# A change to a kernel

A Trainium2 kernel in raw Bass. Each change is traced through the code before it is run; then its result is given, and at the end why.

## The inputs

From the reference program:

~~~python
kernel_name = 'mk_early_fusion_embed_d1_tok_img768_r4_804004'
~~~

The reference program's inputs, by name, type and shape:

~~~text
x: float32 [64, 3, 64, 64]
x_txt: int32 [64, 77]
mask_BS_i1_0: int32 [64, 77]
pos_BS: int32 [64, 77]
mask_BS_i0_1: int32 [64, 77]
itok_BS_0_3: int32 [64, 77]
itok_BS_0_9: int32 [64, 77]
L0_tok_W: float32 [192, 768]
L0_tok_b: float32 [192]
L0_txt_W_word: float32 [30522, 192]
L0_txt_W_type: float32 [2, 192]
L0_txt_W_pos: float32 [128, 192]
L0_txt_W_match_ent: float32 [2, 192]
L0_txt_W_sf_ent: float32 [4, 192]
L0_txt_W_match_tok: float32 [2, 192]
L0_txt_W_sf_tok: float32 [4, 192]
L0_txt_W_etype: float32 [10, 192]
L0_txt_W_atype_ent: float32 [2, 192]
L0_txt_W_amatch: float32 [4, 192]
L0_txt_ln_gamma: float32 [192]
L0_txt_ln_beta: float32 [192]
L0_attn_w_qkv: float32 [192, 768]
L0_attn_temp: float32 [12, 1]
L0_attn_w_out: float32 [768, 192]
L0_attn_b_out: float32 [192]
L0_ffn_P: float32 [8, 192, 16]
L0_ffn_C: float32 [8, 64, 16]
L0_ffn_W1: float32 [8, 64, 16, 32]
L0_ffn_b1: float32 [8, 64, 32]
L0_ffn_W2: float32 [8, 64, 32, 16]
L0_ffn_b2: float32 [8, 64, 16]
L0_ffn_G1: float32 [128, 64]
L0_ffn_g1b: float32 [64]
L0_ffn_G2: float32 [64, 192]
L0_ffn_g2b: float32 [192]
~~~

## The kernel

This version passes the check below. Parts that the changes do not touch are left out, as marked.

~~~python
from contextlib import ExitStack
import numpy as np
import concourse.bass as bass
from concourse import mybir
from concourse.alu_op_type import AluOpType as ALU
ACT = mybir.ActivationFunctionType
AX = mybir.AxisListType
F32 = mybir.dt.float32
BF16 = mybir.dt.bfloat16
I32 = mybir.dt.int32
B = 64
NI, NT = 16, 77
N = NI + NT
TOK = B * N
D = 192
# ... lines 16 to 24 left out
CH = INNER // 128
UB = 4
UT = UB * N
ST = 124
SUB = UT // ST
UNITS = B // UB
S, R, M, H, G = 8, 16, 64, 32, 64
E = S * M
TN = 496
# ... lines 34 to 36 left out
PAIRS = S // 2
# ... lines 38 to 45 left out
LATE = 28200
ARENA = 38840
CHOSEN = 3.0e38
EPS_TXT, EPS_LN = 1e-12, 1e-5
# ... lines 50 to 52 left out
RING = 7
# ... lines 54 to 70 left out
def wait(eng, sem, value):
    if isinstance(value, int) and value <= 0:
        return
    eng.wait_ge(sem, value)
def dve_gated(tile, duo, piece=1):
    before = sum(d < duo for d in DVE_DUOS)
# ... lines 77 to 79 left out
    before = sum(1 if d in POOL_DUOS else 2 for d in range(duo))
# ... lines 81 to 100 left out
def build(nc, t):
    with ExitStack() as ctx:
        def sem(name):
            return ctx.enter_context(nc.semaphore(name))
        def sb(name, shape, dt=F32):
            return ctx.enter_context(nc.sbuf_tensor(name, shape, dt))
# ... lines 107 to 115 left out
        b2p = sb("b2_pad", [128, PAIRS, 32])
# ... lines 117 to 136 left out
        ring = ctx.enter_context(nc.psum_tensor("ring", [128, RING, 512], F32))
        code_bank = ctx.enter_context(nc.psum_tensor("code", [128, 512], F32))
        pair0, pair1 = ring[:, 0:2], ring[:, 2:4]
        banks = [ring[:, 4], ring[:, 5], ring[:, 6], code_bank]
# ... lines 141 to 177 left out
        cl = Carver(LATE)
        w1h = cl(128, [3, 2048], BF16)
        b1h = cl(32, [3, 512], BF16)
        wq = cl(DH2, [2, INNER])
        wout = cl(128, [CH, D])
        cl_weights_end = cl.at
        bout = cl(ST, [D])
# ... lines 185 to 191 stand in the diff
        wv = c2(128, [CH, UT])
# ... lines 193 to 203 stand in the diff
            xT[k] = c2(DH2, [2, UT])
        x0 = c2(ST, [SUB, D])
        xr = c2(ST, [SUB, D])
        xb = c2(ST, [SUB, D])
        norm_tiles("A")
        w2pi = c2(128, [CH, UT])
        n2 = c2(128, [CH, UB])
        n2m = c2(128, [CH, UB])
        inv = c2(128, [CH, UB])
        lsel = c2(128, [UB, CH, 32])
        lg = c2(128, [N])
        nmax = c2(128, [1])
# ... lines 216 to 224 stand in the diff
        dots = c2(128, [CH, UB])
        dsc = c2(128, [CH, UB])
        dmi = c2(128, [CH, UB])
        natt = c2(128, [CH, UB])
        attention_end = c2.at
        mh2 = c2(ST, [SUB])
        norm_tiles("G")
        h1 = c2(ST, [SUB, D])
        zf = c2(128, [UT])
        zr = c2(128, [UT])
        zh = c2(128, [3, UT], BF16)
        sc = c2(ST, [SUB, S, M + 8])
# ... lines 237 to 245 left out
        gr = c2(ST, [SUB, S])
        rt = c2(SUB * S, [ST])
        ct = Carver(LATE, LATE + 3 * 1024 + 3 * 256)
        gh = ct(128, [4, UT])
        bt = ct(128, [UT])
# ... lines 251 to 298 left out
        s_st = {k: sem(f"stats_{k}") for k in "AG"}
        s_mv = {k: sem(f"moments_{k}") for k in "AG"}
# ... lines 301 to 306 stand in the diff
        s_wp = sem("w_product")
        s_wv, s_wsq = sem("w_copied"), sem("w_squared")
        s_nm, s_inv, s_L = sem("norms_floored"), sem("norms_inverted"), sem("head_weights")
        s_lg, s_lt, s_lm, s_pe = sem("logits"), sem("logits_tempered"), sem("logits_max"), sem("logits_exp")
# ... lines 311 to 317 stand in the diff
        s_o, s_hp, s_h1, s_h1d = sem("attended"), sem("out_product"), sem("h1_ready"), sem("h1_stored")
        s_z, s_zf, s_z1, s_zr, s_z2, s_z3, s_zd = (sem("z_product"), sem("z_copied"), sem("z_part1"), sem("z_rest"),
                                                   sem("z_part2"), sem("z_part3"), sem("z_stored"))
        s_sp, s_sc, s_v8, s_v4, s_mr = (sem("scores"), sem("scores_copied"), sem("top8"), sem("top4"),
                                        sem("chosen_marked"))
        s_sd, s_se, s_gu, s_gs, s_gr = (sem("scores_shifted"), sem("scores_exp"), sem("gates_raw"),
                                        sem("top4_summed"), sem("gate_scales_made"))
        s_vd, s_vx = sem("top4_shifted"), sem("top4_exp")
        s_rp, s_rt, s_rd = sem("gate_scales_transposed"), sem("gate_scales_copied"), sem("gate_scales_stored")
        s_gt, s_gc, s_gd = sem("gates_transposed"), sem("gates_copied"), sem("gates_stored")
# ... lines 328 to 335 left out
        def wait_apart(eng, *waits):
            held = [(sm, v if isinstance(v, int) else eng.to_reg(v)) for sm, v in waits]
            if any(not isinstance(v, int) for _, v in held):
                eng.wait_ge(s_const, 1)
            for sm, v in held:
                wait(eng, sm, v)
        def duo_banks(duo):
            low = bank_of((duo, 0))
            assert duo not in WRAPS
            return ring[:, low:low + 2, 0:TN]
# ... lines 346 to 352 stand in the diff
        h0_u = h0.rearrange("(u s p) d -> u p s d", s=SUB, p=ST)
        h1_u = h1d.rearrange("(u s p) d -> u p s d", s=SUB, p=ST)
# ... lines 355 to 365 left out
        s_bp, s_bt, s_bd, s_bl = (sem("bias_product"), sem("bias_copied"), sem("bias_stored"),
# ... lines 367 to 376 left out
        def has(u):
            return not isinstance(u, int) or 0 <= u < UNITS
# ... lines 379 to 387 left out
        def _(sp):
# ... lines 389 to 433 left out
            for a in range(2):
                for e in range(EB):
                    for g in range(EB):
                        rows = slice(64 * a + 16 * e, 64 * a + 16 * e + 16)
# ... lines 438 to 451 left out
            def store_codes(u):
                wait_apart(sp, (s_z3, u + 1))
                for p in range(3):
                    sp.dma_start(zq[p, :, bass.ds(u * UT, UT)], zh[:, p]).then_inc(s_zd, 16)
            def store_gates(u):
                wait_apart(sp, (s_gc, SUB * (u + 1)))
                sp.dma_start(gq_w[:, :, bass.ds(u * UT, UT)], gh).then_inc(s_gd, 16)
            def store_bias(u):
                wait_apart(sp, (s_bt, u + 1))
                sp.dma_start(bq[:, bass.ds(u * UT, UT)], bt).then_inc(s_bd, 16)
            def store_scales(u):
# ... lines 463 to 481 stand in the diff
                for i in range(6):
                    sp.dma_start(zst[R * i:R * i + R, half],
                                 zq_r[ZP[i], half, :, :, bass.ds(tile * TN, TN)]).then_inc(s_zl[half], 16)
            def load_gates(tile, o):
                for h in range(2):
                    sp.dma_start(gst[64 * h:64 * h + 64, o],
# ... lines 488 to 500 stand in the diff
                sp.dma_start(bias_t, bq[:, bass.ds(tile * TN, TN)]).then_inc(s_bl, 16)
                sp.dma_start(scale_t, rq[:, bass.ds(tile * TN, TN)].unsqueeze(1).to_broadcast([S, R, TN])).then_inc(s_bl, 16)
# ... lines 503 to 535 left out
        def _(pool):
            p_ = nc.gpsimd
# ... lines 538 to 580 left out
                    gather(jj + 2, 1 - k)
            text_rstd(9)
# ... lines 583 to 596 stand in the diff
                p_.tensor_tensor(zr, zf, zh[:, 0], ALU.subtract).then_inc(s_zr, 1)
            def z_part3(u):
                pool.wait_ge(s_z2, u + 1)
                p_.tensor_tensor(zh[:, 2], zr, zh[:, 1], ALU.subtract).then_inc(s_z3, 1)
            def shift(u, s):
                pool.wait_ge(s_v8, SUB * u + s + 1)
                wait(pool, s_se, SUB * (u - 1) + s + 1)
                p_.tensor_tensor(sd[:, s].rearrange("p (a b) -> p a b", a=S), sc[:, s, :, 0:M],
                                 v8[:, s, :, 0:1].to_broadcast([ST, S, M]), ALU.subtract).then_inc(s_sd, 1)
# ... lines 606 to 608 left out
            def attended(u, c):
                if c == 0:
                    pool.wait_ge(s_na, u + 1)
                    pool.wait_ge(s_w2pi, CH * (u + 1))
                o = wpi[:, c].rearrange("p (b n) -> p b n", b=UB)
                p_.tensor_tensor(o, o, natt[:, c].unsqueeze(2).to_broadcast([128, UB, N]), ALU.mult).then_inc(s_o, 1)
            def residual_biased(u):
                pool.wait_ge(s_xr, 16 * (u + 1))
                wait(pool, s_h1, 2 * u)
                p_.tensor_tensor(xb, xr, bout.unsqueeze(1).to_broadcast([ST, SUB, D]), ALU.add).then_inc(s_xb, 1)
# ... lines 619 to 652 stand in the diff
            pool.wait_ge(s_ones, 1)
            pool.wait_ge(s_z3, UNITS)
            p_.memset(y1[G:G + 1], 1.0).then_inc(s_ones, 1)
            def gate_duo(tile, duo):
                quad, block, k, j = parts(duo)
                if duo == first_pool[block // EB]:
                    pool.wait_ge(s_gl[block // EB], 32 * (tile + 1))
# ... lines 660 to 682 left out
        def _(act):
            a_ = nc.scalar
# ... lines 685 to 690 left out
            def mean_off(jj):
                act.wait_ge(s_tneg, jj + 1)
                wait(act, s_tmul, jj - 1)
                for bb in range(4):
                    last = a_.activation(tnorm[:, jj % 2, bb], emb[:, jj % 2, D * bb:D * bb + D], ACT.Identity,
                                         bias=tneg[:, bb:bb + 1])
                last.then_inc(s_xm, 1)
            def b2_placed():
                for o in range(2):
                    rows = slice(64 * o, 64 * o + 64)
# ... lines 701 to 707 left out
            for jj in range(JJ):
# ... lines 709 to 727 left out
                if jj == 8:
# ... lines 729 to 731 left out
                    for g in range(EB):
                        for o in range(2):
                            last = a_.copy(w2o[:, g, o, :, :, 16 * o:16 * o + 16], w2v[:, g, o])
                    last.then_inc(s_w2c, 1)
                if jj == 9:
                    act.wait_ge(s_ws, 1)
                    a_.copy(w1h[:, 1], w1r)
# ... lines 739 to 744 stand in the diff
                    last = a_.activation(xn[k][:, s], src[:, s], ACT.Identity, bias=nb[k][:, s:s + 1],
                                         scale=rs[k][:, s:s + 1])
                last.then_inc(s_xn[k], 1)
            def copy_xT(k, u):
                act.wait_ge(s_tp[k], u + 1)
                a_.copy(xT[k], ring[0:DH2, 4:6, 0:UT]).then_inc(s_xt_[k], 1)
# ... lines 751 to 757 stand in the diff
                                         accum_out=n2[:, c, b:b + 1])
                last.then_inc(s_wsq, 1)
# ... lines 760 to 762 left out
                    stack_bias(p)
            def copy_bias(u):
# ... lines 765 to 801 stand in the diff
                a_.activation(se[:, s], sd[:, s], ACT.Exp).then_inc(s_se, 1)
            def top4_exp(u):
# ... lines 804 to 809 stand in the diff
                    if u == 0:
                        act.wait_ge(s_stack, 16 * 9)
                    wait(act, s_gd, 16 * u)
                    wait(act, s_bp, u)
# ... lines 814 to 871 stand in the diff
                if duo in DVE_DUOS:
                    for k in range(2):
                        act.wait_ge(s_hp1, 2 * (DUOS * tile + duo) + k + 1)
                        product = duo_bank(duo, k)
                        a_.activation(product, product, ACT.Gelu_apprx_tanh).then_inc(s_hid, 1)
# ... lines 877 to 891 left out
            def gelu_out(tile):
                act.wait_ge(s_f1, tile + 1)
                a_.activation(y1[0:G], ring[0:G, bank_of(("f1", 0)), 0:TN], ACT.Gelu_apprx_tanh,
                              bias=g1b[:]).then_inc(s_y1, 1)
# ... lines 896 to 909 left out
        def _(dve):
# ... lines 911 to 948 left out
            def text_step(jj, par):
# ... lines 950 to 969 left out
                for bb in range(4):
                    last = v_.bn_aggr(tmv[:, bb], tst[:, bb])
                last.then_inc(s_tmv, 1)
                dve.wait_ge(s_tmv, jj + 1)
                v_.tensor_scalar(tneg, tmv[:, :, 0], -1.0, None, ALU.mult).then_inc(s_tneg, 1)
# ... lines 975 to 981 stand in the diff
            dve.wait_ge(s_tl, 16 * 2)
            type_set(slice(EARLY, B * NT))
# ... lines 984 to 1001 left out
            v_.tensor_tensor(b1h[:, 2], b1r, b1h[:, 1], ALU.subtract)
# ... lines 1003 to 1010 stand in the diff
            dve.wait_ge(s_c2d, 1)
            dve.wait_ge(s_w2l, 16 * (6 + UB + S))
            def bn_stats(k, u, src):
                for s in range(SUB):
# ... lines 1015 to 1029 stand in the diff
                for g in range(S):
                    last = v_.max(v8[:, s, g], sc[:, s, g, 0:M])
                last.then_inc(s_v8, 1)
# ... lines 1033 to 1040 left out
            def raw(u, s):
                n = SUB * u + s
                dve.wait_ge(s_se, n + 1)
                dve.wait_ge(s_mr, n + 1)
                wait(dve, s_gt, n - SUB + 1)
                v_.scalar_tensor_tensor(out=gu[:, s].rearrange("p (a b) -> p a b", a=S), in0=mr[:, s, :, 0:M],
                                        scalar=CHOSEN, in1=se[:, s].rearrange("p (a b) -> p a b", a=S),
                                        op0=ALU.is_equal, op1=ALU.mult).then_inc(s_gu, 1)
            def top4_shifted(u):
                dve.wait_ge(s_v8, SUB * (u + 1))
                wait(dve, s_vx, u)
                v_.tensor_tensor(vd, v8[:, :, :, 0:4], v8[:, :, :, 0:1].to_broadcast([ST, SUB, S, 4]),
                                 ALU.subtract).then_inc(s_vd, 1)
            def top4_summed(u):
                dve.wait_ge(s_vx, u + 1)
                v_.tensor_reduce(gs, vx, AX.X, ALU.add).then_inc(s_gs, 1)
            def scales_made(u):
                dve.wait_ge(s_gs, u + 1)
                wait(dve, s_rp, u)
                v_.reciprocal(gr, gs).then_inc(s_gr, 1)
            def pi_recip(u):
                dve.wait_ge(s_pe, u + 1)
# ... lines 1063 to 1086 stand in the diff
                v_.tensor_copy(rsc[:, c], pb[:, :, N]).then_inc(s_rsc, 1)
            def attn_dots(u, c):
                dve.wait_ge(s_w2pi, CH * u + c + 1)
                v_.tensor_reduce(dots[:, c], w2pi[:, c].rearrange("p (b n) -> p b n", b=UB), AX.X,
                                 ALU.add).then_inc(s_dt, 1)
            def dots_scaled(u):
                dve.wait_ge(s_dt, CH * (u + 1))
                dve.wait_ge(s_rsc, CH * (u + 1))
                v_.tensor_tensor(dsc, dots, rsc, ALU.mult).then_inc(s_ds, 1)
            def dots_negated(u):
                dve.wait_ge(s_ds, u + 1)
                v_.tensor_scalar(dmi, dsc, -1.0, -1.0, ALU.mult, ALU.add).then_inc(s_dm, 1)
            def neg_attn(u):
                dve.wait_ge(s_dm, u + 1)
                v_.reciprocal(natt, dmi).then_inc(s_na, 1)
            def norms_floored(u):
                dve.wait_ge(s_wsq, CH * (u + 1))
                v_.tensor_scalar(n2m, n2, 1e-24, None, ALU.max).then_inc(s_nm, 1)
            def norms_inverted(u):
                dve.wait_ge(s_nm, u + 1)
                v_.reciprocal(inv, n2m).then_inc(s_inv, 1)
            def head_weights(u):
                dve.wait_ge(s_inv, u + 1)
                for b in range(UB):
                    last = v_.tensor_tensor(lsel[:, b, :, 0:HEADS], maskh,
                                            inv[:, :, b:b + 1].to_broadcast([128, CH, HEADS]), ALU.mult)
# ... lines 1113 to 1119 stand in the diff
            def residual(u, half):
                dve.wait_ge(s_hp, 2 * u + half + 1)
                if half == 0:
                    dve.wait_ge(s_xb, u + 1)
                    wait(dve, s_h1d, 16 * u)
                    wait(dve, s_xn["G"], u)
                    v_.tensor_tensor(h1[:, 0:2], banks[3][0:ST, 0:2 * D].rearrange("p (a b) -> p a b", a=2),
                                     xb[:, 0:2], ALU.add).then_inc(s_h1, 1)
                else:
                    v_.tensor_tensor(h1[:, 2], banks[2][0:ST, 0:D], xb[:, 2], ALU.add).then_inc(s_h1, 1)
                    if u == UNITS - 1:
                        v_.memset(zst[96:ZROWS], 1.0).then_inc(s_ones, 1)
            def bn_stats_x0(u):
                dve.wait_ge(s_x0, 16 * (u + 1))
                bn_stats("A", u, x0)
            def bn_stats_h1(u):
# ... lines 1136 to 1217 stand in the diff
                quad, block, k, j = parts(duo)
# ... lines 1219 to 1255 left out
        def _(pe):
# ... lines 1257 to 1288 left out
            def transposes(k, u):
                pe.wait_ge(s_xn[k], u + 1)
                if k == "A":
                    wait(pe, s_gc, SUB * (u - 3) + 2)
                else:
                    pe.wait_ge(s_xt_["A"], min(u + 3, UNITS))
                    wait(pe, s_gc, SUB * (u - 1) + 2)
                for s in range(SUB):
                    for h in range(2):
                        last = t_.transpose(banks[h][0:DH2, ST * s:ST * s + ST], xn[k][:, s, DH2 * h:DH2 * h + DH2],
                                            ident[0:ST, 0:ST])
                last.then_inc(s_tp[k], 1)
# ... lines 1301 to 1358 stand in the diff
                last.then_inc(s_gt, 1)
# ... lines 1360 to 1423 stand in the diff
            pe.wait_ge(s_gc, SUB * UNITS)
            pe.wait_ge(s_stack, 16 * 9)
# ... lines 1426 to 1439 left out
            def hidden(tile, duo):
# ... lines 1441 to 1444 left out
                for p in range(2):
# ... lines 1446 to 1448 left out
                    for q in range(4):
                        mm = t_.matmul(bank[32 * q:32 * q + 32], w1s[:, x + 32 * q:x + 32 * q + 32], zst[:, o, j + p],
                                       start=True, stop=True)
                    mm.then_inc(s_hp1, 1)
            def decode(tile, quad):
# ... lines 1454 to 1459 left out
                for j in range(PAIRS):
                    mm = t_.matmul(code_bank[32 * j:32 * j + 32, 0:TN], w2p[:, chunk(2 * j + o, eb, k)],
# ... lines 1462 to 1513 left out
    rows = [a[n].shape[0] for n, _ in tables]
# ... lines 1515 to 1552 left out
~~~

## The check

Each version is built for the chip and then run in the instruction-level simulator with its race detector on. The run must end, and the outputs must be finite and agree with the reference within bounds. A version can fail by a data race, a semaphore race, a deadlock, NaN or inf, wrong values, a read of memory that it has not written, or a refusal by the build. The simulator fills memory that was never written with NaN and refuses most reads of bytes that still belong to an earlier tile.

## Change 1, to the kernel above

~~~diff
--- before.py
+++ after.py
@@ -185,7 +185,6 @@
         tempc = cl(128, [1])
         maskh = cl(128, [CH, HEADS])
         headsel = cl(128, [CH, 128])
-        unitsel = cl(128, [UB])
         pz = cl(DH2, [2, 128])
         cbd = cl(128, [E])
         c2 = Carver(0, LATE)
@@ -193,11 +192,12 @@
         wsq = c2(128, [CH, UT])
         wpi = c2(128, [CH, UT])
         attended_end = c2.at
-        st, mv, ve, nb, rs, xn, xT = {}, {}, {}, {}, {}, {}, {}
+        st, mv, ve, nm, nb, rs, xn, xT = {}, {}, {}, {}, {}, {}, {}, {}
         def norm_tiles(k):
             st[k] = c2(ST, [SUB, 6])
             mv[k] = c2(ST, [SUB, 2])
             ve[k] = c2(ST, [SUB])
+            nm[k] = c2(ST, [SUB])
             nb[k] = c2(ST, [SUB])
             rs[k] = c2(ST, [SUB])
             xn[k] = c2(ST, [SUB, D])
@@ -216,9 +216,7 @@
         pe_ = c2(128, [N])
         psm = c2(128, [1])
         prc = c2(128, [1])
-        pi = c2(128, [N])
-        pis = c2(128, [UB, N + 1])
-        prs = c2(128, [1])
+        pix = c2(128, [N + 1])
         pss = c2(128, [1])
         pse = c2(128, [1])
         rsc = c2(128, [CH, UB])
@@ -301,6 +299,7 @@
         s_ve = {k: sem(f"var_eps_{k}") for k in "AG"}
         s_nb = {k: sem(f"mean_term_{k}") for k in "AG"}
         s_rs = {k: sem(f"rstd_{k}") for k in "AG"}
+        s_nmean = {k: sem(f"mean_negated_{k}") for k in "AG"}
         s_xn = {k: sem(f"normed_{k}") for k in "AG"}
         s_tp = {k: sem(f"transposed_{k}") for k in "AG"}
         s_xt_ = {k: sem(f"xT_copied_{k}") for k in "AG"}
@@ -311,7 +310,6 @@
         s_pr, s_pi, s_ps, s_pse, s_pix = (sem("pi_recip"), sem("pi_made"), sem("pi_sum"), sem("pi_sum_eps"),
                                           sem("pi_complete"))
         s_pb = sem("pi_spread")
-        s_prs, s_pip = sem("pi_sum_recip"), sem("pi_placed")
         s_wpi, s_rsc = sem("w_pi"), sem("pi_scale_copied")
         s_w2pi = sem("w2_pi")
         s_dt, s_ds, s_dm, s_na = sem("dots_summed"), sem("dots_scaled"), sem("dots_negated"), sem("neg_attn")
@@ -346,7 +344,7 @@
         def duo_bank(duo, k):
             return ring[:, bank_of((duo, k)), 0:TN]
         def gt_bank(s):
-            return (banks[0], banks[1], pair1[:, 1])[s]
+            return banks[s]
         def chunk(s, hb, k):
             return (s * KH + k) * EB + hb
         h0_b = h0.rearrange("(b n) d -> b n d", b=B)
@@ -463,19 +461,21 @@
                 wait_apart(sp, (s_rt, u + 1))
                 sp.dma_start(rq_u[u], rt).then_inc(s_rd, 16)
             def pass_sp(i):
-                n2, n1, u1, u2, u3 = i + 2, i + 1, i - 1, i - 2, i - 3
-                if has(u3):
-                    store_codes(u3)
-                    store_bias(u3)
-                    store_scales(u3)
+                n2, n1, u1, u2, u3, u4 = i + 2, i + 1, i - 1, i - 2, i - 3, i - 4
                 if has(n2):
                     load_x0(n2)
+                if has(u4):
+                    store_scales(u4)
+                if has(u3):
+                    store_gates(u3)
+                if has(u2):
+                    store_codes(u2)
                 if has(u1):
                     store_h1(u1)
                 if has(n1):
                     load_xr(n1)
-                if has(u2):
-                    store_gates(u2)
+                if has(u3):
+                    store_bias(u3)
             for i in range(-2, UNITS + 1):
                 pass_sp(i)
             def load_codes(tile, half):
@@ -488,13 +488,15 @@
                                  gq_r[o, :, :, bass.ds(tile * TN, TN)]).then_inc(s_gl[o], 16)
             sp.wait_ge(s_h1, 2 * UNITS)
             sp.wait_ge(s_zd, 48 * (UNITS - 2))
-            sp.wait_ge(s_gd, 16 * (UNITS - 2))
+            sp.wait_ge(s_gd, 16 * (UNITS - 3))
             load_codes(0, 0)
             load_gates(0, 0)
             pass_sp(UNITS + 1)
             load_codes(0, 1)
             load_gates(0, 1)
             pass_sp(UNITS + 2)
+            pass_sp(UNITS + 3)
+            pass_sp(UNITS + 4)
             stage2_over(sp)
             def load_bias(tile):
                 wait_apart(sp, (s_cb, tile))
@@ -583,14 +585,18 @@
             text_rstd(10)
             stage1_over(pool)
             p_.memset(lsel, 0.0)
-            p_.memset(pis, 0.0)
             p_.memset(mh2, -0.5).then_inc(s_c2, 1)
             pool.wait_ge(s_c2, 7)
             def rstd(k, u, eps):
                 wait_apart(pool, (s_mv[k], u + 1), (s_xn[k], u))
+                p_.tensor_scalar_mul(nm[k], mv[k][:, :, 0], -1.0).then_inc(s_nmean[k], 1)
                 p_.tensor_scalar_add(ve[k], mv[k][:, :, 1], eps).then_inc(s_ve[k], 1)
                 pool.wait_ge(s_ve[k], u + 1)
                 p_.tensor_tensor(rs[k], ve[k], mh2, ALU.pow).then_inc(s_rs[k], 1)
+            def mean_term(k, u):
+                pool.wait_ge(s_nmean[k], u + 1)
+                pool.wait_ge(s_rs[k], u + 1)
+                p_.tensor_tensor(nb[k], nm[k], rs[k], ALU.mult).then_inc(s_nb[k], 1)
             def z_rest(u):
                 pool.wait_ge(s_zf, u + 1)
                 pool.wait_ge(s_z1, u + 1)
@@ -619,34 +625,37 @@
             def pass_pool(i):
                 n2, u0, u1, u2 = i + 2, i, i - 1, i - 2
                 if has(u1):
-                    attended(u1, 0)
-                    attended(u1, 1)
                     attended(u1, 2)
-                if has(u2):
-                    shift(u2, 0)
-                if has(u1):
                     attended(u1, 3)
                     attended(u1, 4)
                     attended(u1, 5)
                 if has(u2):
+                    z_rest(u2)
+                    shift(u2, 0)
                     shift(u2, 1)
-                    shift(u2, 2)
-                    z_rest(u2)
+                    z_part3(u2)
+                if has(n2):
+                    rstd("A", n2, EPS_LN)
                 if has(u0):
                     residual_biased(u0)
                 if has(u1):
                     rstd("G", u1, EPS_LN)
+                    mean_term("G", u1)
                 if has(u0):
                     w2_pi(u0, 0)
+                if has(n2):
+                    mean_term("A", n2)
+                if has(u0):
                     w2_pi(u0, 1)
                     w2_pi(u0, 2)
                     w2_pi(u0, 3)
                     w2_pi(u0, 4)
                     w2_pi(u0, 5)
                 if has(u2):
-                    z_part3(u2)
-                if has(n2):
-                    rstd("A", n2, EPS_LN)
+                    shift(u2, 2)
+                if has(u0):
+                    attended(u0, 0)
+                    attended(u0, 1)
             pool.wait_ge(s_w2l, 16 * (6 + UB + S))
             for i in range(-2, UNITS + 2):
                 pass_pool(i)
@@ -739,6 +748,7 @@
                     a_.copy(b1h[:, 1], b1r).then_inc(s_wc, 1)
             stage1_over(act)
             def norm(k, u, src):
+                act.wait_ge(s_rs[k], u + 1)
                 act.wait_ge(s_nb[k], u + 1)
                 wait(act, s_tp[k], u)
                 for s in range(SUB):
@@ -751,7 +761,7 @@
             def w_copy(u, c):
                 act.wait_ge(s_wp, CH * u + c + 1)
                 wait(act, s_w2pi, CH * (u - 1) + c + 1)
-                src = pair0[:, c % 2, 0:UT]
+                src = ring[:, c % 4, 0:UT]
                 a_.copy(wv[:, c], src).then_inc(s_wv, 1)
                 for b in range(UB):
                     last = a_.activation(wsq[:, c, N * b:N * b + N], src[:, N * b:N * b + N], ACT.Square,
@@ -765,37 +775,31 @@
                 act.wait_ge(s_bp, u + 1)
                 act.wait_ge(s_rp, u + 1)
                 wait(act, s_bd, 16 * u)
-                a_.copy(bt, pair1[:, 0, 0:UT]).then_inc(s_bt, 1)
+                a_.copy(bt, banks[2][:, 0:UT]).then_inc(s_bt, 1)
             def copy_scales(u):
                 act.wait_ge(s_rp, u + 1)
                 wait(act, s_rd, 16 * u)
-                a_.copy(rt, pair1[0:SUB * S, 0, UT:UT + ST]).then_inc(s_rt, 1)
+                a_.copy(rt, banks[2][0:SUB * S, UT:UT + ST]).then_inc(s_rt, 1)
             def z_copy(u):
                 act.wait_ge(s_z, u + 1)
                 wait(act, s_zr, u)
-                a_.copy(zf, pair1[:, 1, 0:UT]).then_inc(s_zf, 1)
+                a_.copy(zf, code_bank[:, 0:UT]).then_inc(s_zf, 1)
             def z_part1(u):
                 act.wait_ge(s_z, u + 1)
                 wait(act, s_zd, 48 * u)
-                a_.copy(zh[:, 0], pair1[:, 1, 0:UT]).then_inc(s_z1, 1)
+                a_.copy(zh[:, 0], code_bank[:, 0:UT]).then_inc(s_z1, 1)
             def z_part2(u):
                 act.wait_ge(s_zr, u + 1)
                 a_.copy(zh[:, 1], zr).then_inc(s_z2, 1)
             def scores_copy(u, s):
-                act.wait_ge(s_sp, SUB * u + s + 1)
+                act.wait_ge(s_sp, SUB * (u + 1))
                 wait(act, s_mr, SUB * (u - 1) + s + 1)
                 wait(act, s_sd, SUB * (u - 1) + s + 1)
-                a_.copy(sc[:, s, :, 0:M], banks[2][0:ST, :].rearrange("p (a b) -> p a b", a=S)).then_inc(s_sc, 1)
+                a_.copy(sc[:, s, :, 0:M].rearrange("p (j a) b -> p j a b", j=PAIRS),
+                        ring[0:ST, 0:PAIRS, 128 * s:128 * s + 128].rearrange("p j (a b) -> p j a b", a=2)).then_inc(s_sc, 1)
             def logits_exp(u):
                 act.wait_ge(s_lm, u + 1)
                 a_.activation(pe_, lg, ACT.Exp, bias=nmax, accum_out=psm).then_inc(s_pe, 1)
-            def pi_placed(u):
-                act.wait_ge(s_pi, u + 1)
-                wait(act, s_pb, CH * u)
-                for b in range(UB):
-                    rows = slice(32 * b, 32 * b + 32)
-                    last = a_.copy(pis[rows, b, 0:N], pi[rows])
-                last.then_inc(s_pip, 1)
             def scores_exp(u, s):
                 act.wait_ge(s_sd, SUB * u + s + 1)
                 wait(act, s_gu, SUB * (u - 1) + s + 1)
@@ -804,6 +808,8 @@
                 act.wait_ge(s_vd, u + 1)
                 wait(act, s_gs, u)
                 a_.activation(vx, vd, ACT.Exp).then_inc(s_vx, 1)
+                if u == UNITS - 1:
+                    a_.activation(psm[0:1], psm[0:1], ACT.Gelu_apprx_tanh)
             def gates_copy(u, s):
                 act.wait_ge(s_gt, SUB * u + s + 1)
                 if s == 0:
@@ -814,58 +820,52 @@
                 a_.copy(gh[:, :, ST * s:ST * s + ST],
                         gt_bank(s)[:, 0:4 * ST].rearrange("p (a b) -> p a b", a=4)).then_inc(s_gc, 1)
             def pass_act(i):
-                n1, u0, u1, u2, u3 = i + 1, i, i - 1, i - 2, i - 3
+                n1, u0, u1, u2, u3, u4 = i + 1, i, i - 1, i - 2, i - 3, i - 4
+                if has(u1):
+                    w_copy(u1, 3)
+                    w_copy(u1, 4)
+                    w_copy(u1, 5)
                 if has(u3):
+                    z_copy(u3)
+                    z_part1(u3)
+                if has(u4):
+                    top4_exp(u4)
+                if has(u3):
+                    scores_copy(u3, 0)
+                    scores_copy(u3, 1)
                     z_part2(u3)
+                    scores_exp(u3, 0)
+                    scores_copy(u3, 2)
+                if has(u1):
+                    logits_exp(u1)
+                if has(u4):
+                    gates_copy(u4, 2)
+                if has(u3):
+                    scores_exp(u3, 1)
+                    gates_copy(u3, 0)
+                    gates_copy(u3, 1)
+                if has(u4):
+                    copy_bias(u4)
+                if has(u2):
+                    norm("G", u2, h1)
+                if has(u0):
+                    copy_xT("A", u0)
+                if has(n1):
+                    norm("A", n1, x0)
                 if has(u0):
                     w_copy(u0, 0)
+                if has(u4):
+                    copy_scales(u4)
+                if has(u0):
                     w_copy(u0, 1)
                 if has(u2):
-                    scores_copy(u2, 0)
+                    copy_xT("G", u2)
+                if has(u3):
+                    scores_exp(u3, 2)
                 if has(u0):
                     w_copy(u0, 2)
-                    w_copy(u0, 3)
-                if has(u2):
-                    scores_copy(u2, 1)
-                    scores_exp(u2, 0)
-                if has(u0):
-                    w_copy(u0, 4)
-                if has(u2):
-                    scores_copy(u2, 2)
-                if has(u3):
-                    copy_bias(u3)
-                if has(u2):
-                    z_part1(u2)
-                if has(u0):
-                    w_copy(u0, 5)
-                if has(u2):
-                    scores_exp(u2, 1)
-                    scores_exp(u2, 2)
-                if has(u3):
-                    copy_scales(u3)
-                if has(n1):
-                    norm("A", n1, x0)
-                if has(u2):
-                    gates_copy(u2, 0)
-                    top4_exp(u2)
-                if has(u0):
-                    logits_exp(u0)
-                if has(u2):
-                    gates_copy(u2, 1)
-                if has(u0):
-                    pi_placed(u0)
-                if has(u2):
-                    gates_copy(u2, 2)
-                if has(n1):
-                    copy_xT("A", n1)
-                if has(u1):
-                    norm("G", u1, h1)
-                    copy_xT("G", u1)
-                    z_copy(u1)
-            for i in range(-1, UNITS + 2):
+            for i in range(-1, UNITS + 4):
                 pass_act(i)
-            a_.activation(psm[0:1], psm[0:1], ACT.Gelu_apprx_tanh)
-            pass_act(UNITS + 2)
             act.wait_ge(s_ones, 2)
             act.wait_ge(s_w, 64)
             def gelu(tile, duo):
@@ -975,7 +975,6 @@
             onehots(0, 0)
             onehots(1, 1)
             v_.memset(headsel, 0.0)
-            v_.memset(unitsel, 0.0)
             v_.memset(b2p[:], 0.0)
             v_.memset(w2p[:], 0.0).then_inc(s_zero, 1)
             text_step(0, 0)
@@ -1003,8 +1002,6 @@
             v_.tensor_tensor(w1h[:, 2], w1r, w1h[:, 1], ALU.subtract).then_inc(s_ws, 1)
             stage1_over(dve)
             dve.wait_ge(s_zero, 1)
-            for b in range(UB):
-                v_.memset(unitsel[32 * b:32 * b + 32, b:b + 1], 1.0)
             v_.memset(sc[:, :, :, M:M + 8], SENTINEL)
             v_.memset(v4, SENTINEL).then_inc(s_c2d, 1)
             dve.wait_ge(s_c2, 7)
@@ -1015,15 +1012,10 @@
                     last = v_.bn_stats(st[k][:, s], src[:, s])
                 last.then_inc(s_st[k], 1)
             def bn_aggr(k, u):
-                wait_apart(dve, (s_st[k], u + 1))
+                wait_apart(dve, (s_st[k], u + 1), (s_ve[k], u), (s_nmean[k], u))
                 for s in range(SUB):
                     last = v_.bn_aggr(mv[k][:, s], st[k][:, s])
                 last.then_inc(s_mv[k], 1)
-            def mean_term(k, u):
-                dve.wait_ge(s_rs[k], u + 1)
-                wait(dve, s_xn[k], u)
-                v_.scalar_tensor_tensor(out=nb[k], in0=mv[k][:, :, 0], scalar=-1.0, in1=rs[k],
-                                        op0=ALU.mult, op1=ALU.mult).then_inc(s_nb[k], 1)
             def top8(u, s):
                 n = SUB * u + s
                 wait_apart(dve, (s_sc, n + 1), (s_sd, n - SUB + 1))
@@ -1063,24 +1055,22 @@
                 v_.reciprocal(prc, psm).then_inc(s_pr, 1)
             def pi_made(u):
                 dve.wait_ge(s_pr, u + 1)
-                wait(dve, s_pip, u)
-                v_.tensor_scalar(pi, pe_, prc, None, ALU.mult).then_inc(s_pi, 1)
+                wait(dve, s_pb, CH * u)
+                v_.tensor_scalar(pix[:, 0:N], pe_, prc, None, ALU.mult).then_inc(s_pi, 1)
             def pi_sum(u):
                 dve.wait_ge(s_pi, u + 1)
-                v_.tensor_reduce(pss, pi, AX.X, ALU.add).then_inc(s_ps, 1)
+                v_.tensor_reduce(pss, pix[:, 0:N], AX.X, ALU.add).then_inc(s_ps, 1)
             def pi_sum_eps(u):
                 dve.wait_ge(s_ps, u + 1)
                 v_.tensor_scalar(pse, pss, 1e-8, None, ALU.add).then_inc(s_pse, 1)
             def pi_complete(u):
                 dve.wait_ge(s_pse, u + 1)
-                v_.reciprocal(prs, pse).then_inc(s_prs, 1)
-            def pi_scale_placed(u):
-                dve.wait_ge(s_prs, u + 1)
                 wait(dve, s_pb, CH * u)
-                v_.tensor_scalar(pis[:, :, N], unitsel, prs, None, ALU.mult).then_inc(s_pix, 1)
+                v_.reciprocal(pix[:, N:N + 1], pse).then_inc(s_pix, 1)
             def w_pi(u, c):
-                dve.wait_ge(s_pb, CH * u + c + 1)
-                pb = pair0[:, c % 2, 0:UB * (N + 1)].rearrange("p (b n) -> p b n", b=UB)
+                dve.wait_ge(s_pb, CH * u + (5 if c < 5 else 6))
+                x = (N + 1) * (c % 5)
+                pb = ring[:, 0:UB, x:x + N + 1]
                 v_.tensor_tensor(wpi[:, c].rearrange("p (b n) -> p b n", b=UB),
                                  wv[:, c].rearrange("p (b n) -> p b n", b=UB), pb[:, :, 0:N],
                                  ALU.mult).then_inc(s_wpi, 1)
@@ -1113,7 +1103,7 @@
                 last.then_inc(s_L, 1)
             def logits_tempered(u):
                 dve.wait_ge(s_lg, u + 1)
-                v_.tensor_scalar(lg, pair1[:, 0, 0:N], tempc, None, ALU.mult).then_inc(s_lt, 1)
+                v_.tensor_scalar(lg, banks[2][:, 0:N], tempc, None, ALU.mult).then_inc(s_lt, 1)
             def logits_max(u):
                 dve.wait_ge(s_lt, u + 1)
                 v_.tensor_reduce(nmax, lg, AX.X, ALU.max, negate=True).then_inc(s_lm, 1)
@@ -1136,82 +1126,85 @@
                 dve.wait_ge(s_h1, 2 * (u + 1))
                 bn_stats("G", u, h1)
             def pass_dve(i):
-                n1, u0, u1, u2, u3 = i + 1, i, i - 1, i - 2, i - 3
-                if has(u3):
-                    top8(u3, 2)
-                if has(u0):
-                    mean_term("A", u0)
-                if has(u3):
-                    top4_shifted(u3)
+                n2, u0, u1, u2, u3 = i + 2, i, i - 1, i - 2, i - 3
                 if has(u1):
-                    norms_floored(u1)
-                    norms_inverted(u1)
+                    dots_scaled(u1)
+                if has(n2):
+                    bn_stats_x0(n2)
+                if has(u1):
+                    dots_negated(u1)
                 if has(u3):
                     top4(u3, 2)
                 if has(u1):
-                    head_weights(u1)
+                    neg_attn(u1)
                 if has(u3):
-                    raw(u3, 1)
                     mark(u3, 2)
-                if has(u1):
-                    logits_tempered(u1)
+                if has(u0):
+                    norms_floored(u0)
+                    norms_inverted(u0)
+                if has(u3):
+                    top4_shifted(u3)
+                if has(u0):
+                    head_weights(u0)
                 if has(u3):
                     raw(u3, 2)
-                if has(u1):
-                    logits_max(u1)
-                if has(u2):
-                    residual(u2, 0)
-                if has(u1):
-                    pi_recip(u1)
-                    pi_made(u1)
-                if has(u2):
-                    residual(u2, 1)
-                if has(u1):
-                    pi_sum(u1)
-                if has(u2):
-                    bn_stats_h1(u2)
-                    bn_aggr("G", u2)
-                if has(u1):
-                    pi_sum_eps(u1)
-                    pi_complete(u1)
-                    pi_scale_placed(u1)
-                if has(n1):
-                    bn_stats_x0(n1)
-                if has(u2):
-                    mean_term("G", u2)
-                if has(u1):
-                    w_pi(u1, 0)
-                    w_pi(u1, 1)
-                    attn_dots(u1, 0)
-                    w_pi(u1, 2)
-                if has(n1):
-                    bn_aggr("A", n1)
-                if has(u1):
-                    w_pi(u1, 3)
-                    attn_dots(u1, 1)
-                    w_pi(u1, 4)
-                    w_pi(u1, 5)
-                    attn_dots(u1, 2)
-                    attn_dots(u1, 3)
-                    attn_dots(u1, 4)
-                    attn_dots(u1, 5)
-                if has(u3):
                     top4_summed(u3)
-                if has(u1):
-                    dots_scaled(u1)
-                    dots_negated(u1)
-                    neg_attn(u1)
+                if has(n2):
+                    bn_aggr("A", n2)
                 if has(u3):
                     scales_made(u3)
                 if has(u2):
                     top8(u2, 0)
+                if has(u0):
+                    logits_tempered(u0)
+                if has(u2):
+                    top8(u2, 1)
                     top4(u2, 0)
+                if has(u0):
+                    logits_max(u0)
+                if has(u2):
                     mark(u2, 0)
-                    top8(u2, 1)
+                if has(u0):
+                    pi_recip(u0)
+                if has(u2):
                     top4(u2, 1)
+                if has(u0):
+                    pi_made(u0)
+                if has(u2):
+                    raw(u2, 0)
+                if has(u0):
+                    pi_sum(u0)
+                if has(u2):
                     mark(u2, 1)
-                    raw(u2, 0)
-            for i in range(-1, UNITS + 3):
+                if has(u0):
+                    pi_sum_eps(u0)
+                if has(u1):
+                    residual(u1, 0)
+                if has(u0):
+                    pi_complete(u0)
+                if has(u2):
+                    raw(u2, 1)
+                if has(u1):
+                    residual(u1, 1)
+                    bn_stats_h1(u1)
+                    bn_aggr("G", u1)
+                if has(u0):
+                    w_pi(u0, 0)
+                    w_pi(u0, 1)
+                    w_pi(u0, 2)
+                    w_pi(u0, 3)
+                    w_pi(u0, 4)
+                    attn_dots(u0, 0)
+                    w_pi(u0, 5)
+                    attn_dots(u0, 1)
+                    attn_dots(u0, 2)
+                    attn_dots(u0, 3)
+                if has(u2):
+                    top8(u2, 2)
+                if has(u0):
+                    attn_dots(u0, 4)
+                    attn_dots(u0, 5)
+            for i in range(-2, UNITS + 3):
                 pass_dve(i)
             first_dve = [min(d for d in DVE_DUOS if d >= DUOS // 2 * o) for o in range(2)]
             def gate_duo(tile, duo):
@@ -1301,58 +1294,71 @@
             def w_product(u, c):
                 if c == 0:
                     pe.wait_ge(s_xt_["A"], u + 1)
-                if c < 2:
-                    wait(pe, s_rsc, CH * (u - 1) + 5 + c)
-                else:
-                    wait(pe, s_wsq, CH * u + c - 1)
-                o = pair0[:, c % 2, 0:UT]
+                if c == 0:
+                    wait(pe, s_rsc, CH * u)
+                if c >= 4:
+                    wait(pe, s_wsq, CH * u + c - 3)
+                o = ring[:, c % 4, 0:UT]
                 for h in range(2):
                     mm = t_.matmul(o, wq[:, h, 128 * c:128 * c + 128], xT["A"][:, h], start=(h == 0), stop=(h == 1))
                 mm.then_inc(s_wp, 1)
             def bias(u):
                 pe.wait_ge(s_gc, SUB * (u + 1))
-                wait(pe, s_lt, u + 3 if has(u + 2) else UNITS)
+                pe.wait_ge(s_h1, min(2 * (u + 3), 2 * UNITS))
                 for j in range(PAIRS):
-                    mm = t_.matmul(pair1[32 * j:32 * j + 32, 0, 0:UT], b2p[:, j], gh[:, j], start=True, stop=True)
+                    mm = t_.matmul(banks[2][32 * j:32 * j + 32, 0:UT], b2p[:, j], gh[:, j], start=True, stop=True)
                 mm.then_inc(s_bp, 1)
             def scales_transposed(u):
                 pe.wait_ge(s_gr, u + 1)
-                t_.transpose(pair1[0:SUB * S, 0, UT:UT + ST], gr.rearrange("p a b -> p (a b)"),
+                t_.transpose(banks[2][0:SUB * S, UT:UT + ST], gr.rearrange("p a b -> p (a b)"),
                              ident[0:ST, 0:ST]).then_inc(s_rp, 1)
             def z_product(u):
                 pe.wait_ge(s_xt_["G"], u + 1)
-                wait(pe, s_gc, SUB * u)
+                pe.wait_ge(s_h1, 2 * u + 1)
                 for h in range(2):
-                    mm = t_.matmul(pair1[:, 1, 0:UT], pz[:, h], xT["G"][:, h], start=(h == 0), stop=(h == 1))
+                    mm = t_.matmul(code_bank[:, 0:UT], pz[:, h], xT["G"][:, h], start=(h == 0), stop=(h == 1))
                 mm.then_inc(s_z, 1)
             def scores(u, s):
                 if s == 0:
                     pe.wait_ge(s_zf, u + 1)
-                    pe.wait_ge(s_h1, 2 * (u + 1))
-                wait(pe, s_sc, SUB * u + s)
-                t_.matmul(banks[2][0:ST, :], zf[:, ST * s:ST * s + ST], cbd, start=True, stop=True).then_inc(s_sp, 1)
+                    wait(pe, s_wsq, min(CH * (u + 3), CH * UNITS))
+                    wait(pe, s_rsc, min(CH * (u + 2), CH * UNITS))
+                for j in range(PAIRS):
+                    rows = slice(32 * j, 32 * j + 32)
+                    last = t_.matmul(ring[0:ST, j, 128 * s:128 * s + 128], zf[rows, ST * s:ST * s + ST],
+                                     cbd[rows, 128 * j:128 * j + 128], start=True, stop=True)
+                last.then_inc(s_sp, 1)
             def logits(u):
                 pe.wait_ge(s_L, u + 1)
-                wait(pe, s_bt, u - 2)
-                wait(pe, s_rt, u - 2)
+                wait(pe, s_h1, 2 * (u - 1))
+                wait(pe, s_bt, u - 3)
+                wait(pe, s_rt, u - 3)
                 for c in range(CH):
                     for b in range(UB):
-                        last = t_.matmul(pair1[32 * b:32 * b + 32, 0, 0:N], lsel[:, b, c],
+                        last = t_.matmul(banks[2][32 * b:32 * b + 32, 0:N], lsel[:, b, c],
                                          wsq[:, c, N * b:N * b + N], start=(c == 0), stop=(c == CH - 1),
                                          skip_group_check=True)
                 last.then_inc(s_lg, 1)
             def spread_pi(u, c):
                 pe.wait_ge(s_pix, u + 1)
-                pe.wait_ge(s_pip, u + 1)
-                if c < 2:
-                    pe.wait_ge(s_wsq, CH * u + 5 + c)
+                if c == 0:
+                    pe.wait_ge(s_wsq, CH * (u + 1))
+                    wait(pe, s_sc, SUB * (u - 1))
+                if c == 5:
+                    pe.wait_ge(s_rsc, CH * u + 5)
+                x = (N + 1) * (c % 5)
+                for b in range(UB):
+                    rows = slice(32 * b, 32 * b + 32)
+                    last = t_.matmul(ring[:, b, x:x + N + 1], headsel[rows, c], pix[rows], start=True, stop=True)
+                last.then_inc(s_pb, 1)
+            def gates_transposed(u, s):
+                pe.wait_ge(s_gu, SUB * u + s + 1)
+                if s == 2:
+                    pe.wait_ge(s_lt, min(u + 4, UNITS))
+                    wait(pe, s_bt, u)
+                    wait(pe, s_rt, u)
                 else:
-                    wait(pe, s_rsc, CH * u + c - 1)
-                t_.matmul(pair0[:, c % 2, 0:UB * (N + 1)], headsel[:, c], pis.rearrange("p b n -> p (b n)"),
-                          start=True, stop=True).then_inc(s_pb, 1)
-            def gates_transposed(u, s):
-                pe.wait_ge(s_z1, u + 1)
-                pe.wait_ge(s_gu, SUB * u + s + 1)
+                    pe.wait_ge(s_xt_["G"], u + 1)
                 for q in range(4):
                     last = t_.transpose(gt_bank(s)[:, ST * q:ST * q + ST], gu[:, s, 128 * q:128 * q + 128],
                                         ident[0:ST, 0:ST])
@@ -1360,64 +1366,60 @@
             def out_product(u, s):
                 if s == 0:
                     pe.wait_ge(s_o, CH * (u + 1))
-                    wait(pe, s_h1, 2 * u - 1)
+                    wait(pe, s_z1, u)
                 if s == 2:
-                    wait(pe, s_sc, SUB * u)
+                    wait(pe, s_gc, SUB * (u - 1))
                 o = banks[3][0:ST, D * s:D * s + D] if s < 2 else banks[2][0:ST, 0:D]
                 for c in range(CH):
                     last = t_.matmul(o, wpi[:, c, ST * s:ST * s + ST], wout[:, c], start=(c == 0), stop=(c == CH - 1))
                 if s > 0:
                     last.then_inc(s_hp, 1)
             def pass_pe(i):
-                u0, u1, u2, u3 = i, i - 1, i - 2, i - 3
-                if has(u3):
-                    gates_transposed(u3, 0)
-                if has(u2):
-                    out_product(u2, 1)
-                if has(u1):
-                    logits(u1)
+                u0, u1, u2, u3, u4 = i, i - 1, i - 2, i - 3, i - 4
                 if has(u2):
                     out_product(u2, 2)
                 if has(u3):
-                    gates_transposed(u3, 1)
-                    gates_transposed(u3, 2)
-                if has(u0):
-                    transposes("A", u0)
+                    gates_transposed(u3, 0)
                 if has(u1):
                     spread_pi(u1, 0)
                     spread_pi(u1, 1)
                     spread_pi(u1, 2)
                     spread_pi(u1, 3)
-                if has(u2):
-                    transposes("G", u2)
+                    spread_pi(u1, 4)
+                if has(u4):
+                    bias(u4)
+                if has(u3):
+                    gates_transposed(u3, 1)
+                if has(u4):
+                    scales_transposed(u4)
+                if has(u0):
+                    transposes("A", u0)
                 if has(u1):
-                    spread_pi(u1, 4)
                     spread_pi(u1, 5)
-                if has(u2):
-                    z_product(u2)
                 if has(u0):
                     w_product(u0, 0)
                     w_product(u0, 1)
                 if has(u2):
-                    scores(u2, 0)
+                    transposes("G", u2)
                 if has(u0):
                     w_product(u0, 2)
                     w_product(u0, 3)
+                    w_product(u0, 4)
+                    w_product(u0, 5)
                 if has(u2):
+                    z_product(u2)
+                    scores(u2, 0)
                     scores(u2, 1)
-                if has(u3):
-                    bias(u3)
-                if has(u0):
-                    w_product(u0, 4)
-                if has(u2):
                     scores(u2, 2)
-                if has(u3):
-                    scales_transposed(u3)
-                if has(u0):
-                    w_product(u0, 5)
+                if has(u0):
+                    logits(u0)
                 if has(u1):
                     out_product(u1, 0)
-            for i in range(UNITS + 3):
+                if has(u3):
+                    gates_transposed(u3, 2)
+                if has(u1):
+                    out_product(u1, 1)
+            for i in range(UNITS + 4):
                 pass_pe(i)
             pe.wait_ge(s_bt, UNITS)
             pe.wait_ge(s_rt, UNITS)
~~~

### Trace

1. The diff in order.
- Constants and tiles: `unitsel`, `pi`, `pis` and `prs` go. `pix` [128, 94] and `nm[k]` come.
- Semaphores: `s_nmean` is added; `s_prs` and `s_pip` go.
- `gt_bank(s)` becomes `banks[s]`, so s=2 moves from ring bank 3 to ring bank 6.
- SP: stores are re-staggered (scales at i-4, gates and bias at i-3, codes at i-2), with two more passes.
- Pool: `rstd` also writes `nm`, `mean_term` moves here, and `pass_pool` is reordered.
- ACT: W copies read ring banks 0 to 3. Bias and scales read `banks[2]`, z reads `code_bank`, scores read ring 0 to 3. A fourth lag is added.
- DVE: `pix` replaces `pis`, `w_pi` reads ring 0 to 3, and logits are read from `banks[2]`. Order changes.
- PE: the same bank moves, new waits, new order, and passes to UNITS+3.

2. `nm`, `nb` and `mv`. For u=0, `rstd` waits `s_mv` ≥ 1 and writes `nm`, `ve` and `rs`; `mean_term` waits `s_nmean` ≥ 1 and `s_rs` ≥ 1. At u=1 `rstd` waits `s_xn` ≥ 1, and norm 0 has by then read `nb` and `rs`. `bn_aggr` now waits `s_ve` ≥ u and `s_nmean` ≥ u, so both Pool reads of `mv` finish before it is rewritten. All operands are SBUF. Closed.

3. `pix`. Columns 0:93 are written by `pi_made` and column 93 by `pi_complete`, which increments `s_pix`; `spread_pi` waits it. Both writers wait `s_pb` ≥ 6u. The matmul contracts 32 rows at 32*b into ring bank b. Could different row tiles hit one bank, which the Trainium skill (PSUM page) calls unsafe? Row tile b goes to bank b alone, and five chunks need 5*94 = 470 columns of 512. Chunk 5 returns to x=0 after `s_rsc` ≥ 6u+5. Closed by those indices and that wait.

4. Scores. Row group 32j goes to bank j, columns 128s to 128s+127; `cbd` is cut as rows 32j by columns 128j. The copy view `p j (a b)` matches `p (j a) b`. Is the bank free? `scores(u,0)` waits wsq of unit u+2 and rsc of unit u+1, and `spread_pi(u+2,0)` waits `s_sc` ≥ 3(u+1). ACT waits all three scores before copying, so no copy meets a score write. Closed.

5. W product. Chunks 0 to 3 use banks 0 to 3. c=0 waits `s_rsc` ≥ 6u; c=4 waits wsq ≥ 6u+1 and c=5 waits ≥ 6u+2, so banks 0 and 1 have been copied. `w_pi` rewrites `wpi` only after `residual(u-1,1)`, which waits the last out product. Closed.

6. Deadlock, pass i=10 on PE. `out_product(8,2)` needs `s_gc` ≥ 21, which is `gates_copy(6,2)` in ACT pass 10. Its transpose is in PE pass 9 behind `s_lt` ≥ 10, met by `logits_tempered(9)` in DVE pass 9. `bias(6)` needs `s_h1` ≥ 18, and `residual(8,1)` needs the product just issued. `spread_pi(9,0)` needs `pi_complete(9)`, whose `logits_exp(9)` is in ACT pass 10 after `scores_copy(7,2)`. `transposes("A",10)` needs `s_gc` ≥ 23, met by `gates_copy(7,1)` ahead of `copy_xT`. `scores(8,0)` needs W copies 3 to 5 of unit 10, which open ACT pass 11 before `z_copy(8)` and the score copies. No cycle appears. `attended(9,0)` needs `neg_attn(9)` at the head of DVE pass 10, also free.

7. Last trips. PE and ACT reach UNITS+3, so u4 ends at UNITS-1; DVE reaches UNITS+2 and Pool UNITS+1. SP passes UNITS+1 to UNITS+3 drain the rest. `s_gd` ≥ 16*(UNITS-3) covers units 0 and 1, which tile 0 (496 tokens) needs. The stage-2 tile placement is left out and not guessed at.

8. `code_bank`. `z_product(u)` waits `s_h1` ≥ 2u+1, after the residual has read its half. `out_product(u,0)` waits `s_z1` ≥ u, after both ACT reads of the previous z. Closed for u=0 too, because the first occupant has nothing before it.

9. `banks[2]`. It now holds logits, out product s=2, gates s=2, bias and scales. Who holds `out_product(u,2)` behind the DVE read of logits? In PE order, `logits(u+1)` is issued in pass u+1 and `out_product(u,2)` opens pass u+2. Its own wait is `wait(pe, s_gc, SUB * (u - 1))`.
Middle trip, u=8: `s_gc` ≥ 21 means gates 6 are copied, and `gates_transposed(6,2)` had waited `s_lt` ≥ 10, so `logits_tempered(9)` has read the bank. Ordered.
First trip, u=0: the value is -3 and `wait` returns without a wait. In pass 1 the `gates_transposed(u3,2)` call has u3=-2, so `has` is false and no `s_lt` wait is issued.

10. Does another chain order `logits_tempered(1)` before `out_product(0,2)`? PE after `logits(1)` runs `out_product(0,0)`, waiting `s_o` ≥ 6 and `s_z1` ≥ 0 (none), then `out_product(0,1)` with no wait, then `out_product(0,2)`. `s_o` ≥ 6 comes from Pool's attended calls, which wait `s_na` ≥ 1. `neg_attn(0)` stands in DVE pass 1 before `norms_floored(1)`, `head_weights(1)` and `logits_tempered(1)`. Those attended calls therefore depend on nothing as late as the logits read. `s_lt` reaches 2 only after the read, and no PE wait has asked for it.

11. The accesses: DVE reads `banks[2][:, 0:N]`, columns 0 to 92 on 128 partitions; PE writes `banks[2][0:ST, 0:D]`, columns 0 to 191 on 124 partitions. They overlap in bytes and in bank, on different engines. By the Trainium skill (PSUM page) a TensorE write and a VectorE read on one bank and quadrant must be guarded by a semaphore. Trip u=1 repeats it: `s_gc` ≥ 0 is skipped, u3=-1 in pass 2 does not exist, and `s_z1` ≥ 1 says nothing about `s_lt` ≥ 3. In the old code logits lay in `pair1[:, 0]`, apart from this product.

12. Other users of that bank: `logits(u)` waits `s_h1` ≥ 2(u-1), `s_bt` and `s_rt`; `bias(u)` waits `s_h1` and `s_gc`. These hold at the ends as well.

13. Weighing: steady-state ordering is complete and no cycle was found. The fault is in pipeline fill, where the guard borrowed from the gate transposes is absent for units 0 and 1. The missing edge is independent of timing, so a race detector should report it before any wrong value matters. The forecast is a data race on ring bank 6.

Verdict before the run: it fails with a data race (chance of passing: 7 in 100).

### Result

The version failed with a data race.

~~~text
PsumBankConflict: PSUM bank conflict (core 0): PE WRITE(ring) and the earlier DVE READ(ring) both use PSUM bank 6, partitions 0-31, and nothing orders them: the earlier instruction is DVE instruction #274 and engine PE is only synchronized with DVE instructions through #270.
Prior Instruction I-7949 : DVE TensorScalarPtr wait:S[logits]>=2 out=[dt.float32@arena_set+12852:[[38840, 128], [1, 93]]] in=[dt.float32@ring_set+3072:[[3584, 128], [1, 93]], dt.float32@arena_set+34920:[[38840, 128], [1, 1]]] op0=AluOpType.mult reverse0=False op1=AluOpType.bypass reverse1=False apply_transpose=False is_tensor_scalar_addr=False is_scalar_tensor_tensor=False is_tensor_tensor_scan=False negate_second_output=False  update:S[logits_tempered]++1
Current Instruction I-13397 :  PE Matmult out=[dt.float32@ring_set+3072:[[3584, 124], [1, 192]]] in=[dt.float32@arena_set+33576:[[38840, 128], [1, 192]], dt.float32@arena_set+4712:[[38840, 128], [1, 124]]] start_tensor_calc=True stop_tensor_calc=False tile_size=(128, 128) tile_position=(0, 0) 
~~~

## Trying a fix

Steps 9 to 11 found this: the DVE read waiting `S[logits]>=2` is `logits_tempered(1)`, and the PE Matmult is `out_product(0,2)` in bank 6. PE is synchronized through DVE #270, short of #274. A repair must make `out_product(u,2)` wait `s_lt` ≥ u+2, capped at UNITS.

~~~diff
--- before.py
+++ after.py
@@ -1369,4 +1369,5 @@
                     wait(pe, s_z1, u)
                 if s == 2:
+                    pe.wait_ge(s_lt, min(u + 2, UNITS))
                     wait(pe, s_gc, SUB * (u - 1))
                 o = banks[3][0:ST, D * s:D * s + D] if s < 2 else banks[2][0:ST, 0:D]
~~~

The wait covers units 0 and 1; later `gates_transposed(u-2,2)` already waited for the same count. The new risk is a cycle in the fill. `logits_tempered(1)` needs nothing from `out_product(0,2)`, and `logits_tempered(2)` needs `residual(0,1)` and the scores of unit 0, both fed by PE pass 2, before `out_product(1,2)`. The other printed bank handovers hold at the first trips. A hidden fault in left-out stage-2 lines remains possible. Chance of passing: 82 in 100.

The patched version failed with a data race.

~~~text
RaceCondition: Serialization hazard (Pool instruction with Q7 core 4 writing SBUF partitions 64-79 then Pool instruction with Q7 core 0 writing SBUF partitions 64-79): the earlier instruction is Pool instruction #510 and engine Pool is only synchronized with Pool instructions through #509 when the current instruction issues; two Q7 cores both reading, or both writing, the same 16 SBUF partitions at the same time can corrupt data and hang the Pool engine (seen on trn2 hardware). Make the Pool engine wait for the earlier instruction's completion before it issues the current one.
Earlier instruction:
I-1919 :  PL TensorTensor wait:S[scores_exp]>=45 out=[dt.float32@arena_set+21358:[[38840, 124], [1, 512]]] in=[dt.float32@arena_set+17646:[[38840, 124], [72, 8], [1, 64]], dt.float32@arena_set+18350:[[38840, 124], [8, 8], [0, 64]]] op=AluOpType.subtract  update:S[scores_shifted]++1
[cut]
~~~

### A second try, on top of the first

The bank 6 conflict of the first try is gone; another fault that it hid now shows. The earlier instruction is Pool #510: its wait `scores_exp` ≥ 45 is SUB*14+3, so it is `shift(15,2)`, on 124 partitions from 0, where core 4 writes 64-79. The message is cut before the current instruction. Core 0 writing 64-79 fits `p_.memset(y1[G:G+1], 1.0)`, which starts at partition 64. Before it Pool waits only `s_ones` and `s_z3` ≥ UNITS. Change 1 moved `shift(u2, 2)` behind `z_part3(u2)` and to the end of the pass, so `s_z3` no longer follows the last shift. A repair must wait for that shift, `s_sd` ≥ SUB*UNITS, before the memset; no other printed Pool instruction starts off partition 0.

~~~diff
--- before.py
+++ after.py
@@ -662,4 +662,5 @@
             pool.wait_ge(s_ones, 1)
             pool.wait_ge(s_z3, UNITS)
+            pool.wait_ge(s_sd, SUB * UNITS)
             p_.memset(y1[G:G + 1], 1.0).then_inc(s_ones, 1)
             def gate_duo(tile, duo):
~~~

`s_sd` gets one increment per shift, SUB*UNITS = 48 in all, and the 48th belongs to `shift(15,2)`, the last Pool instruction before the memset. The count is reachable: that shift waits only for `s_v8` and an earlier `s_se`, and neither depends on the second `s_ones` increment. No new cycle appears. What remains is a further hidden fault in the drain or in the left-out stage-2 lines, a moderate risk. Chance of passing: 80 in 100.

The patched version passed the check.

The run confirms that both waits together pass the simulator; the patched version was not run on a chip. They cure both faults and keep every move of the change. The second wait was never run without the first. The cut message does not print the later Pool instruction: that it is the memset of `y1` was inferred, and the passing run, whose only added line makes that memset wait for the last shift, bears it out. From u=2 the PE wait repeats a count that `gates_transposed(u-2, 2)` has already asked for. The possible overlap of `shift(15,2)` with the memset is given up. The printed code shows no further place to mend.

## Why change 1 failed

Where one product in a bank is read before another is written in the same bank and quadrant, an edge is needed from the last read of the one to the first write of the other in every trip, also where a lagged wait is skipped. Change 1 took that need on when it moved the logits into `banks[2]`.

The second fault has its own rule. A Pool instruction that starts at another partition than the earlier one can hand the same 16 partitions to another Q7 core. Where both instructions read them, or both write them, Pool must first wait for the earlier one's completion. Before the change all three shifts stood ahead of `z_part3(u2)`, and the wait on `s_z3` followed them.

A chip is exposed too (not run). The Trainium skill's PSUM page says a TensorE write meeting a VectorE read in one bank and quadrant raises `PSUM_COLLISION` and mostly returns wrong data. An earlier write would also replace the logits.

The trace in hindsight. The forecast of a data race on ring bank 6 was right, and steps 9 to 11 decided it. Step 6's values 21, 10, 18 and 23, step 3's 470 columns and step 5's 6u+1 and 6u+2 hold against the code.

The trip u=1 in step 11 follows from the code, with a value of 0 and `s_lt` ≥ 3 needed; the first run stopped before showing it. The patched version does not have it, since the new wait asks for 3 there. Its pass also bears out, in the simulator, step 6's finding of no cycle.

Step 13 placed the fault in pipeline fill alone. The run of the first try showed another in the drain: step 1 noted that `pass_pool` was reordered, but no step followed the last shift to the memset of `y1`.

To carry over. When a change moves a result into a PSUM bank that another product already uses, evaluate each guard for the first units: a wait lagged by one unit or more is skipped there, and a read it covered only through a later stage's wait is left unordered. When it reorders an engine's pass, check as well which instruction now comes last and whether the waits after the loop still cover it.
